# Separate first-trip schedule for the layer-1 stages, with a retimed loop plan and retimed weight-piece staging

A Trainium2 kernel in raw Bass, reviewed for correctness before it was run.

## The reference

~~~python
import numpy as np
import jax
import jax.numpy as jnp
def _softmax(x, axis=-1):
    return jax.nn.softmax(x, axis=axis)
def _gelu(x):
    return jax.nn.gelu(x, approximate=True)
def _silu(x):
    return jax.nn.silu(x)
def _sigmoid(x):
    return jax.nn.sigmoid(x)
def _layernorm(x, axis=-1, eps=1e-05):
    m = jnp.mean(x, axis=axis, keepdims=True)
    v = jnp.var(x, axis=axis, keepdims=True)
    return (x - m) / jnp.sqrt(v + eps)
def _scatter_add(tgt, idx, src, axis=0):
    return tgt.at[idx].add(src)
def _segment_sum(src, seg, n):
    return jax.ops.segment_sum(src, seg, n)
kernel_name = 'mk_seq_postln_d1_jaxref_r4_360aa1'
def setup_inputs(seed: int=0):
    np.random.seed(seed)
    _w = jnp.asarray
    def _L0_attn_setup():
        import math
        import jax, jax.numpy as jnp
        import numpy as np
        EPS_SUM = 1e-07
        EPS_NORM = 1e-12
        def _l2norm(x, axis):
            n = jnp.sqrt(jnp.sum(x * x, axis=axis, keepdims=True))
            return x / jnp.maximum(n, EPS_NORM)
        key = jax.random.key(seed)
        ks = jax.random.split(key, 5)
        b, N, C = (4, 1024, 256)
        x = jax.random.normal(ks[0], (b, N, C), dtype=jnp.float32)
        Wqkv = jax.random.normal(ks[1], (C, 3 * C), dtype=jnp.float32) / math.sqrt(C)
        bqkv = jax.random.normal(ks[2], (3 * C,), dtype=jnp.float32) * 0.01
        Wln = jax.random.normal(ks[3], (C, C), dtype=jnp.float32) / math.sqrt(C)
        bln = jax.random.normal(ks[4], (C,), dtype=jnp.float32) * 0.01
        return {'x': x, 'Wqkv': Wqkv, 'bqkv': bqkv, 'Wln': Wln, 'bln': bln}
    _L0_attn_in = _L0_attn_setup()
    def _L0_ffn_setup():
        import jax, jax.numpy as jnp
        import numpy as np
        B, S, D = (4, 1024, 256)
        E, H = (16, 128)
        key = jax.random.key(seed)
        k0, k1, k2, k3 = jax.random.split(key, 4)
        std = 1.0 / np.sqrt(D)
        input_tensor = jax.random.normal(k0, (B, S, D), dtype=jnp.float32)
        expert_sel = jax.random.normal(k1, (E, D), dtype=jnp.float32) * std
        keys = jax.random.normal(k2, (E, D, H), dtype=jnp.float32) * std
        values = jax.random.normal(k3, (E, H, D), dtype=jnp.float32) * (1.0 / np.sqrt(E * H))
        return {'input_tensor': input_tensor, 'expert_sel': expert_sel, 'keys': keys, 'values': values}
    _L0_ffn_in = _L0_ffn_setup()
    _d = {'L0_attn_x': _L0_attn_in['x'], 'L0_attn_Wqkv': _L0_attn_in['Wqkv'], 'L0_attn_bqkv': _L0_attn_in['bqkv'], 'L0_attn_Wln': _L0_attn_in['Wln'], 'L0_attn_bln': _L0_attn_in['bln'], 'L0_ffn_expert_sel': _L0_ffn_in['expert_sel'], 'L0_ffn_keys': _L0_ffn_in['keys'], 'L0_ffn_values': _L0_ffn_in['values']}
    _x0 = _d['L0_attn_x']
    _d['L0_attn_x'] = jax.random.normal(jax.random.fold_in(jax.random.key(seed), 1), (8, 1024, 256), dtype=_x0.dtype)
    del _x0
    return _d
def reference(L0_attn_x, L0_attn_Wqkv, L0_attn_bqkv, L0_attn_Wln, L0_attn_bln, L0_ffn_expert_sel, L0_ffn_keys, L0_ffn_values):
    def _L0_attn_ref(x, Wqkv, bqkv, Wln, bln):
        import math
        import jax, jax.numpy as jnp
        import numpy as np
        EPS_SUM = 1e-07
        EPS_NORM = 1e-12
        def _l2norm(x, axis):
            n = jnp.sqrt(jnp.sum(x * x, axis=axis, keepdims=True))
            return x / jnp.maximum(n, EPS_NORM)
        b, N, C = x.shape
        qkv = x @ Wqkv + bqkv
        q, k, v = jnp.split(qkv, 3, axis=2)
        q = q - q.mean(axis=2, keepdims=True)
        k = k - k.mean(axis=2, keepdims=True)
        q2 = q * q
        k2 = k * k
        q2 = q2 / (q2.sum(axis=2, keepdims=True) + EPS_SUM)
        q2 = _l2norm(q2, axis=-1)
        k2 = k2 / (k2.sum(axis=2, keepdims=True) + EPS_SUM)
        k2 = _l2norm(k2, axis=-2)
        kv = jnp.einsum('bnc,bnd->bcd', k2, v)
        t2 = jnp.einsum('bnc,bcd->bnd', q2, kv) / math.sqrt(N)
        return (v + t2) @ Wln + bln
    def _L0_ffn_ref(input_tensor, expert_sel, keys, values):
        import jax, jax.numpy as jnp
        import numpy as np
        B, S, D = (4, 1024, 256)
        E, H = (16, 128)
        sel = jax.nn.sigmoid(jnp.einsum('bsd,ed->bse', input_tensor, expert_sel))
        scores = jax.nn.relu(jnp.einsum('bsd,edh->bseh', input_tensor, keys))
        out = jnp.einsum('bseh,ehv,bse->bsv', scores, values, sel)
        return out
    x = L0_attn_x
    x = _layernorm(x + _L0_attn_ref(x, L0_attn_Wqkv, L0_attn_bqkv, L0_attn_Wln, L0_attn_bln), axis=-1)
    x = _layernorm(x + _L0_ffn_ref(x, L0_ffn_expert_sel, L0_ffn_keys, L0_ffn_values), axis=-1)
    return x
_drawn_inputs = setup_inputs
def setup_inputs(seed=0):
    import zlib
    import numpy as np
    out = dict(_drawn_inputs(seed))
    spreads = {}
    factors = {'L0_attn_bln': 8.0}
    for name, (base, spread) in spreads.items():
        noise = np.random.default_rng([zlib.crc32(name.encode()), seed]).standard_normal(out[name].shape)
        drawn = base * np.exp(spread * noise) if base else spread * noise
        out[name] = jnp.asarray(drawn.astype(out[name].dtype))
    for name, factor in factors.items():
        out[name] = (out[name] * factor).astype(out[name].dtype)
    return out
~~~

## The kernel before

This version passed the check below.

Parts that the change does not touch are left out, as marked.

~~~python
from contextlib import ExitStack
import concourse.bass as bass
from concourse import mybir
F32 = mybir.dt.float32
F32R = mybir.dt.float32r
ALU = mybir.AluOpType
ACT = mybir.ActivationFunctionType
AX_X = mybir.AxisListType.X
P = 128
B, N, C = 8, 1024, 256
E, H = 16, 128
M = C // P
T = N // P
GT = 4
GN = GT * P
G = T // GT
STEPS = G * E
LAG = 1
LOW = 32
EPS_SUM = 1e-7
EPS_NORM = 1e-12
EPS_LN = 1e-5
LIFT = 2.0 ** 20
WPIECES = 8
WPIECE = 2 * M * E * H // WPIECES
PLAN = {
    0: [("QT", 2)], 1: [("QT", 3)], 2: [("OT", 0)], 3: [("OT", 1), ("Y", 4)],
    4: [("Y", 5), ("XT", 4)], 5: [("Y", 6), ("XT", 5)], 6: [("Y", 7), ("XT", 6)],
    7: [("XT", 7), ("QK", 0)], 8: [("QK", 1)], 9: [("GG", 0), ("LG", 1)], 10: [("QK", 2), ("GG", 1)],
    11: [("QK", 3)], 12: [("GG", 2)], 13: [("QK", 4), ("GG", 3)], 14: [("QK", 5)], 15: [("GG", 4)],
    16: [("QK", 6), ("GG", 5)], 17: [("QK", 7)], 18: [("OT", 0), ("GG", 6)],
    19: [("OT", 1), ("GG", 7), ("KS", 0)], 21: [("QT", 0), ("KV", 0)], 22: [("QT", 1), ("Y", 0)],
    23: [("Y", 1), ("XT", 0)], 24: [("Y", 2), ("XT", 1)], 25: [("Y", 3), ("XT", 2)], 26: [("XT", 3)],
    28: [("LG", 0)],
}
RING_KINDS = ("QT", "Y", "XT", "LG", "OT", "KS", "KV")
SPLIT_XT = {4: 0, 8: 1}
SPLIT_X = {5: 0, 10: 1, 13: 2, 16: 3}
BIAS_X = {9: 0, 14: 1, 28: 2, 29: 3}
SCALE_Q = {19: (0,), 20: (1,), 21: (2, 3), 30: (4, 5), 31: (6, 7)}
FIRST_STEP = min(SPLIT_XT)
LAST_STEPS = 5
PIECE_STEPS = ((-1, 9), (-1, 12), (-1, 15), (-1, 17), (0, 1), (0, 3), (0, 5), (0, 7))
PIECE_LOADS = ((-1, 15), (-1, 16), (-1, 18), (-1, 19), (0, 2), (0, 3))
def batch_offset(kind, a):
    if kind in ("Y", "XT"):
        return int(a < GT)
    if kind == "QT":
        return int(a < T // 4)
    if kind == "LG":
        return 1 - a
    return 1
def stages(it, s):
    out = []
    for kind, a in PLAN.get(s, ()):
        if kind == "OT":
            g = 0 if s >= E else -1
            if 0 <= G * it + g < G * B:
                out.append((kind, a, g))
        elif 0 <= it + batch_offset(kind, a) < B:
            out.append((kind, a, batch_offset(kind, a)))
    return out
def ring_uses():
    return [(it, s, kind, a, off) for it in range(-1, B + 1) for s in range(STEPS)
            if not (it < 0 and s < FIRST_STEP) for kind, a, off in stages(it, s) if kind in RING_KINDS]
RING = ring_uses()
RING_AT = {u[:4]: n for n, u in enumerate(RING)}
def build_program(nc, x, xT, wqk, wvT, wln, b_qk, b_v, b_ln, esel, keys, values, ident_in, out):
    with ExitStack() as ctx:
        def sb(name, shape, dt=F32):
            return ctx.enter_context(nc.sbuf_tensor(name, shape, dt))
        def bank(name):
            return ctx.enter_context(nc.psum_tensor(name, [P, 512], F32))
        def sem(name):
            return ctx.enter_context(nc.semaphore(name))
        keys_h, keys_l = sb("keys_h", [P, E, M, H], F32R), sb("keys_l", [P, E, M, H], F32R)
        vals_h, vals_l = sb("vals_h", [P, E, C], F32R), sb("vals_l", [P, E, C], F32R)
        wqk_h, wqk_l = sb("wqk_h", [P, M, 2 * C], F32R), sb("wqk_l", [P, M, 2 * C], F32R)
        wvl_h, wvl_l = sb("wvl_h", [P, M, C], F32R), sb("wvl_l", [P, M, C], F32R)
        esel_h, esel_hl = sb("esel_h", [P, M, P], F32R), sb("esel_hl", [P, M, P], F32R)
        qk_bias = sb("qk_bias", [P, 2 * C])
        bvl = sb("bvl", [P, C])
# ... lines 83 to 174 left out
        def at_least(eng, sm, count):
            if not isinstance(count, int) or count > 0:
                eng.wait_ge(sm, count)
        def stand_at(eng, sm, count):
            at_least(eng, sm, count)
            if not isinstance(count, int):
                eng.sem_inc(stood, 1)
        def ring_place(it, s, kind, a):
# ... lines 183 to 197 left out
        def planned(it, s, kinds):
            return [(k, a, off) for k, a, off in stages(it if isinstance(it, int) else 1, s) if k in kinds]
        def has(it, off, lo=0):
            return not isinstance(it, int) or lo <= it + off < B
        def run(eng, step):
            for s in range(FIRST_STEP, STEPS):
                step(-1, s)
            for s in range(STEPS):
# ... lines 206 to 211 left out
            for s in range(LAST_STEPS):
                step(B, s)
        def it_is(it, s, first):
            return isinstance(it, int) and it < 0 and s == first
        def step_exists(it, s, lag=0):
            return not isinstance(it, int) or 0 <= it * STEPS + s - lag < B * STEPS
        def step_no(it, s, lag=0):
            return it * STEPS + (s - lag)
# ... lines 220 to 226 left out
        def first_group(it, g):
            return isinstance(it, int) and it == 0 and g == 0
        block = ctx.enter_context(nc.Block())
        @block.sync
        def _(sp):
# ... lines 232 to 264 left out
            def step(it, s):
                if isinstance(it, int) and (it, s) in PIECE_LOADS:
                    i = 2 + PIECE_LOADS.index((it, s))
                    sp.wait_ge(piece_lo, i - 1)
                    load_piece(i)
                if s == 0 and has(it, 1):
                    load_half(it, 0)
                if s == 7 and has(it, 1) and not (isinstance(it, int) and it < 0):
                    load_half(it, 1)
                for kind, a, off in planned(it, s, ("LG", "OT")):
                    if kind == "LG":
                        move_rows(it, off, a)
                    else:
                        store_pair(it, off, a)
            run(sp, step)
# ... lines 280 to 282 left out
        def _(pool):
# ... lines 284 to 291 left out
            for i in range(WPIECES):
                if PIECE_STEPS[i][0] < 0:
                    weights_lo(i)
            def spread_group(grp):
                pool.wait_ge(rows_in, grp * 64 + 64)
                for e in range(E):
                    stand_at(pool, gate_applied, grp * E + (e - 1))
                    i, j = divmod(e, 4)
                    nc.gpsimd.partition_broadcast(sel_all[:, e % 2], sel_rows[32 * i:32 * i + 1, j],
                                                  P).then_inc(sel_spread, 1)
                    if isinstance(grp, int) and grp == 0 and (0, e - 2) in PIECE_STEPS:
                        i = PIECE_STEPS.index((0, e - 2))
                        pool.wait_ge(sel_spread, e + 1)
                        weights_lo(i)
                        pool.wait_ge(piece_lo, i + 1)
            pool.wait_ge(setup_dve, 4)
            spread_group(0)
            with pool.Fori(1, B * G) as grp:
                spread_group(grp)
        @block.scalar
        def _(act):
            def copy(dst, src, **kw):
                return nc.scalar.activation(dst, src, ACT.Copy, **kw)
            def setup_hi():
                act.wait_ge(setup_dve, 3)
                copy(wqk_h[:], wqk_raw.rearrange("p m a c -> p m (a c)")).then_inc(setup_act, 1)
                act.wait_ge(setup_pe, 1)
                copy(wvl_h[:].rearrange("p m c -> p (m c)"), down_bank[0][:]).then_inc(setup_act, 1)
                act.wait_ge(constants_set, 4)
                act.wait_ge(small_in, 64)
                copy(esel_hl[:, :, 0:E], esel_raw[:])
                copy(esel_h[:, :, 0:E], esel_raw[:]).then_inc(setup_act, 1)
            def weights_hi(i):
                act.wait_ge(piece_in[i % 2], 16 * (i // 2 + 1))
                copy(piece(i, 0), w_stage[i % 2]).then_inc(piece_hi, 1)
            def split_hi(it, s):
                if s in SPLIT_XT and has(it, 1):
                    h = SPLIT_XT[s]
                    at_least(act, xT_in, (it + 1) * (16 * G) + 16 * (h + 1))
                    at_least(act, y_projected, tile(it, GT * h + GT - 1))
                    copy(xT_h[:, h], xT_raw[:]).then_inc(xT_hi, 1)
                if s in SPLIT_X and has(it, 1):
                    i = SPLIT_X[s]
                    at_least(act, x_in[i // 2], (it + 1) * 16 + 16)
                    at_least(act, g_added, tile(it + 1, 2 * i - 1))
                    copy(x_h[:], x_raw[:, 2 * i:2 * i + 2]).then_inc(x_hi, 1)
            def squares(b, t):
                n = tile(b, t)
                act.wait_ge(qk_biased, n)
                at_least(act, q_transposed, pair(b - 1, t // 2))
                at_least(act, q_scale_set, b)
                nc.scalar.activation(q2[:, t], qk[:, 0:C], ACT.Square,
                                     accum_out=q_sum[:, t:t + 1]).then_inc(q_squared, 1)
                at_least(act, k_summed, n - 2)
                nc.scalar.activation(k2[:, t % 2], qk[:, C:2 * C], ACT.Square,
                                     accum_out=k_sum[:, t % 2:t % 2 + 1]).then_inc(k_squared, 1)
                act.wait_ge(q_squared, n)
                nc.scalar.activation(qk[:, 0:C], q2[:, t], ACT.Square,
                                     accum_out=q4_sum[:, t:t + 1]).then_inc(q_fourth, 1)
            def k_normalised_hi(b, t):
                n = tile(b, t)
                act.wait_ge(k_scaled, n)
                at_least(act, g_added, n - 2)
                at_least(act, kv_projected, b)
                copy(k2_h[:, t % 2], k2[:, t % 2], scale=k_scale[:, t % 2:t % 2 + 1]).then_inc(k_hi, 1)
                at_least(act, k4_summed, n - 1)
                nc.scalar.activation(k4[:], k2[:, t % 2], ACT.Square,
                                     scale=k_scale[:, t % 2:t % 2 + 1]).then_inc(k_fourth, 1)
            def early(it, s):
                for kind, t, off in planned(it, s - 1, ("QK", "KS", "LG")):
                    if kind == "LG":
                        act.wait_ge(logits_summed, half(it + off, t))
                        nc.scalar.activation(sel[:], sel[:], ACT.Sigmoid).then_inc(sel_made, 1)
                    elif kind == "QK":
                        k_normalised_hi(it + off, t)
                        if t == T - 1:
                            act.wait_ge(q_lifted, it + off + 1)
                            nc.scalar.activation(q_root[:], q4_lifted[:], ACT.Sqrt).then_inc(q_rooted, 1)
                    else:
                        act.wait_ge(cols_copied, it + off + 1)
                        nc.scalar.activation(col_norm[:], col_sums[:, 0:M], ACT.Sqrt).then_inc(cols_rooted, 1)
            def late(it, s):
                for kind, a, off in planned(it, s - 1, ("OT",)):
                    n = out_pair(it, off, a)
                    act.wait_ge(z_shift_made, n)
                    for i in range(2):
                        nc.scalar.activation(z[:, a, i], z[:, a, i], ACT.Identity, bias=z_shift[:, a, i:i + 1],
                                             scale=z_rstd[:, a, i:i + 1]).then_inc(out_made, 1)
                for kind, a, off in planned(it, s, ("QK", "GG", "KV", "QT", "Y", "XT", "LG", "OT")):
                    b = it + off
                    if kind == "QK":
                        squares(b, a)
                    elif kind == "GG" and a == T - 1:
                        act.wait_ge(g_added, tile(b, a))
                        copy(gT_h[:].rearrange("p m c -> p (m c)"), g_bank[:]).then_inc(g_hi, 1)
                    elif kind == "KV":
                        for m in range(M):
                            act.wait_ge(kv_summed, b * M + m + 1)
                            act.wait_ge(cols_scaled, b + 1)
                            at_least(act, y_projected, b * T)
                            copy(kvw_h[:, m], kvw[:, m], scale=col_scale[:, m, 0:1]).then_inc(kv_hi, 1)
                    elif kind == "QT":
                        act.wait_ge(q_transposed, pair(b, a))
                        at_least(act, y_projected, tile(b, 2 * a - 3))
                        copy(qT_h[:, a % 2].rearrange("p t m n -> p (t m n)"),
                             ring_of(it, s, kind, a)[:]).then_inc(qT_hi, 1)
                    elif kind == "Y":
                        act.wait_ge(y_aggregated, tile(b, a))
                        nc.scalar.activation(y_std[:, a % 2:a % 2 + 1], y_mv[:, a % 2, 1:2], ACT.Sqrt,
                                             bias=eps_ln[:]).then_inc(y_rooted, 1)
                    elif kind == "XT":
                        g, i = divmod(a, GT)
                        act.wait_ge(x1_transposed, tile(b, a))
                        at_least(act, up_made, (b - 1) * STEPS + (g + 1) * E)
                        copy(x1T_h[:, g, :, i * P:(i + 1) * P],
                             ring_of(it, s, kind, a)[:, 0:C].rearrange("p (m n) -> p m n", m=M)
                             ).then_inc(x1T_hi, 1)
                    elif kind == "LG":
                        act.wait_ge(logits_made, half(b, a))
                        at_least(act, rows_in, b * (64 * G) + 64 * a)
                        copy(sel[:], ring_of(it, s, kind, a)[LOW:LOW + E, :]).then_inc(logits_low, 1)
                    elif kind == "OT":
                        n = out_pair(it, off, a)
                        act.wait_ge(z_aggregated, 2 * n)
                        nc.scalar.activation(z_std[:, a], z_mv[:, a, :, 1], ACT.Sqrt,
                                             bias=eps_ln[:]).then_inc(z_rooted, 1)
            def step(it, s):
# ... lines 419 to 425 left out
                split_hi(it, s)
                if it_is(it, s, 4):
                    setup_hi()
                if isinstance(it, int) and (it, s) in PIECE_STEPS:
                    weights_hi(PIECE_STEPS.index((it, s)))
                if (s - LAG) % E == E - 1 and step_exists(it, s, LAG):
                    f = step_no(it, s, LAG)
                    grp = 2 * it + ((s - LAG) // E)
# ... lines 434 to 441 left out
        def _(dve):
            V = nc.vector
# ... lines 444 to 455 left out
            for a in range(2):
                last = V.tensor_scalar(qk_bias[:, a * C:(a + 1) * C], bqk_raw[:, a], wqk_mean[:, 4 + a:5 + a],
                                       None, ALU.subtract)
            last.then_inc(setup_dve, 1)
            def setup_qk():
                dve.wait_ge(setup_act, 1)
                V.tensor_tensor(wqk_l[:], wqk_raw.rearrange("p m a c -> p m (a c)"), wqk_h[:].bitcast(F32),
                                ALU.subtract).then_inc(setup_dve, 1)
                dve.wait_ge(small_in, 64)
                dve.wait_ge(constants_set, 4)
                for m in range(M):
                    last = V.tensor_scalar(bv_wide[:, m], ones[:], bv_col[:, m:m + 1], None, ALU.mult)
                last.then_inc(setup_dve, 1)
                dve.wait_ge(setup_act, 2)
                V.tensor_tensor(wvl_l[:].rearrange("p m c -> p (m c)"), down_bank[0][:],
                                wvl_h[:].bitcast(F32).rearrange("p m c -> p (m c)"),
                                ALU.subtract).then_inc(setup_dve, 1)
            def setup_rest():
                dve.wait_ge(setup_pe, 2)
                V.tensor_copy(bvl[:], down_bank[1][:, 0:C]).then_inc(setup_dve, 1)
                dve.wait_ge(setup_dve, 8)
                V.tensor_tensor(out_bias[:], bvl[:], bln_raw, ALU.add).then_inc(setup_dve, 1)
                dve.wait_ge(setup_act, 3)
                V.tensor_tensor(esel_hl[:, :, LOW:LOW + E], esel_raw[:], esel_h[:, :, 0:E].bitcast(F32),
                                ALU.subtract).then_inc(setup_dve, 1)
                dve.wait_ge(setup_dve, 10)
            def split_lo(it, s):
                if s - 1 in SPLIT_XT and has(it, 1):
                    h = SPLIT_XT[s - 1]
                    dve.wait_ge(xT_hi, half(it + 1, h))
                    V.tensor_tensor(xT_l[:, h], xT_raw[:], xT_h[:, h].bitcast(F32),
                                    ALU.subtract).then_inc(xT_lo, 1)
                if s - 1 in SPLIT_X and has(it, 1):
                    i = SPLIT_X[s - 1]
                    pair_x = x_raw[:, 2 * i:2 * i + 2]
                    dve.wait_ge(x_hi, pair(it + 1, i))
                    V.tensor_tensor(x_l[:], pair_x, x_h[:].bitcast(F32), ALU.subtract).then_inc(x_lo, 1)
                if s in BIAS_X and has(it, 1):
                    i = BIAS_X[s]
                    pair_x = x_raw[:, 2 * i:2 * i + 2]
                    dve.wait_ge(x_lo, pair(it + 1, i))
                    V.tensor_tensor(pair_x, pair_x, out_bias[:].unsqueeze(1).broadcast_to((P, 2, C)),
                                    ALU.add).then_inc(x_biased, 1)
            def layer_norm(dst, src, mv, rstd):
                return V.tensor_scalar(dst, src, mv[:, 0:1], rstd, ALU.subtract, ALU.mult)
            def early(it, s):
                for kind, a, off in planned(it, s - 1, ("QK", "GG", "KS", "KV", "QT", "Y", "XT", "OT")):
                    b = it + off
                    if kind == "QK":
                        dve.wait_ge(k_squared, tile(b, a))
                        V.tensor_scalar(k_sum_eps[:, a % 2:a % 2 + 1], k_sum[:, a % 2:a % 2 + 1], EPS_SUM,
                                        None, ALU.add).then_inc(k_eps, 1)
                        dve.wait_ge(k_eps, tile(b, a))
                        V.reciprocal(k_scale[:, a % 2:a % 2 + 1],
                                     k_sum_eps[:, a % 2:a % 2 + 1]).then_inc(k_scaled, 1)
                        if a == T - 1:
                            dve.wait_ge(q_fourth, tile(b, a))
                            V.tensor_scalar(q4_lifted[:], q4_sum[:], LIFT * LIFT, 1e-30, ALU.mult,
                                            ALU.max).then_inc(q_lifted, 1)
                            V.tensor_scalar(q_floor[:], q_sum[:], EPS_SUM, EPS_NORM * LIFT, ALU.add,
                                            ALU.mult).then_inc(q_floored, 1)
                    elif kind == "GG" and a == T - 1:
                        dve.wait_ge(g_hi, b + 1)
                        V.tensor_tensor(gT_l[:].rearrange("p m c -> p (m c)"), g_bank[:],
                                        gT_h[:].bitcast(F32).rearrange("p m c -> p (m c)"),
                                        ALU.subtract).then_inc(g_lo, 1)
                    elif kind == "KS":
                        dve.wait_ge(cols_rooted, b + 1)
                        V.reciprocal(col_scale[:], col_norm[:]).then_inc(cols_inverted, 1)
                        dve.wait_ge(cols_inverted, b + 1)
                        V.tensor_scalar(col_scale[:], col_scale[:], float(N) ** -0.5, None,
                                        ALU.mult).then_inc(cols_scaled, 1)
                    elif kind == "KV":
                        for m in range(M):
                            dve.wait_ge(kv_hi, b * M + m + 1)
                            V.scalar_tensor_tensor(out=kvw_l[:, m], in0=kvw[:, m], scalar=col_scale[:, m, 0:1],
                                                   in1=kvw_h[:, m].bitcast(F32), op0=ALU.mult,
                                                   op1=ALU.subtract).then_inc(kv_lo, 1)
                    elif kind == "QT":
                        dve.wait_ge(qT_hi, pair(b, a))
                        V.tensor_tensor(qT_l[:, a % 2].rearrange("p t m n -> p (t m n)"),
# ... lines 537 to 539 left out
                    elif kind == "Y":
# ... lines 541 to 544 left out
                        layer_norm(x1[:, a], y[:, a % 2], y_mv[:, a % 2],
                                   y_rstd[:, a % 2:a % 2 + 1]).then_inc(x1_made, 1)
                    elif kind == "XT":
                        g, i = divmod(a, GT)
                        dve.wait_ge(x1T_hi, tile(b, a))
                        V.tensor_tensor(x1T_l[:, g, :, i * P:(i + 1) * P],
                                        ring_of(it, s - 1, kind, a)[:, 0:C].rearrange("p (m n) -> p m n", m=M),
                                        x1T_h[:, g, :, i * P:(i + 1) * P].bitcast(F32),
                                        ALU.subtract).then_inc(x1T_lo, 1)
                    elif kind == "OT":
                        n = out_pair(it, off, a)
                        dve.wait_ge(z_rooted, n)
# ... lines 557 to 561 left out
            def late(it, s):
                for kind, a, off in planned(it, s, ("QK",)):
                    dve.wait_ge(qk_projected, tile(it + off, a))
                    at_least(dve, q_fourth, tile(it + off, a) - 1)
                    V.tensor_tensor(qk[:], qk_bank[:], qk_bias[:], ALU.add).then_inc(qk_biased, 1)
                for kind, a, off in planned(it, s - 1, ("QK",)):
                    n = tile(it + off, a)
                    p = a % 2
# ... lines 570 to 573 left out
                    if a == 0:
                        at_least(dve, cols_summed, it + off)
                        V.tensor_scalar(k2_total[:], k2[:, p], k_scale[:, p:p + 1], None,
                                        ALU.mult).then_inc(k_summed, 1)
                    else:
                        dve.wait_ge(k_summed, n - 1)
                        V.scalar_tensor_tensor(out=k2_total[:], in0=k2[:, p], scalar=k_scale[:, p:p + 1],
                                               in1=k2_total[:], op0=ALU.mult, op1=ALU.add).then_inc(k_summed, 1)
                    dve.wait_ge(k_fourth, n)
                    if a == 0:
                        V.tensor_copy(k4_total[:], k4[:]).then_inc(k4_summed, 1)
                    else:
                        dve.wait_ge(k4_summed, n - 1)
                        V.tensor_tensor(k4_total[:], k4_total[:], k4[:], ALU.add).then_inc(k4_summed, 1)
                    if a == T - 1:
# ... lines 589 to 593 left out
                        V.reciprocal(q_scale[:], q_root[:]).then_inc(q_scale_set, 1)
                for kind, a, off in planned(it, s, ("KS", "KV", "Y", "LG", "OT")):
                    b = it + off
                    if kind == "KS":
                        dve.wait_ge(cols_summed, b + 1)
                        sums = ring_of(it, s, kind, a)
                        V.tensor_scalar(col_sums[:, 0:M].rearrange("p a b -> p (a b)"), sums[:, 0:2 * M],
                                        EPS_NORM ** 2, None, ALU.max)
                        V.tensor_copy(col_sums[:, M:2 * M].rearrange("p a b -> p (a b)"),
                                      sums[:, 2 * M:4 * M]).then_inc(cols_copied, 1)
                    elif kind == "KV":
                        dve.wait_ge(kv_projected, b + 1)
                        for m in range(M):
                            V.scalar_tensor_tensor(out=kvw[:, m], in0=bvl[:], scalar=col_sums[:, M + m, 0:1],
                                                   in1=ring_of(it, s, kind, a)[:, m * C:(m + 1) * C],
                                                   op0=ALU.mult, op1=ALU.add).then_inc(kv_summed, 1)
                    elif kind == "LG":
                        dve.wait_ge(logits_low, half(b, a))
                        V.tensor_tensor(sel[:], ring_of(it, s, kind, a)[0:E, :], sel[:],
                                        ALU.add).then_inc(logits_summed, 1)
                    elif kind == "Y":
                        n = tile(b, a)
                        dve.wait_ge(y_projected, n)
                        dve.wait_ge(x_biased, pair(b, a // 2))
                        V.tensor_tensor(y[:, a % 2], ring_of(it, s, kind, a)[:, 0:C], x_raw[:, a],
                                        ALU.add).then_inc(y_added, 1)
                        dve.wait_ge(y_added, n)
                        V.bn_stats(y_stats[:, a % 2], y[:, a % 2]).then_inc(y_stated, 1)
                        stand_at(dve, y_stated, n)
                        V.bn_aggr(y_mv[:, a % 2], y_stats[:, a % 2]).then_inc(y_aggregated, 1)
                    elif kind == "OT":
                        n = out_pair(it, off, a)
                        t = GT * (off % G) + 2 * a
                        dve.wait_ge(o_transposed, n)
                        at_least(dve, stored[a], it * (16 * G) + off * 16)
                        if isinstance(it, int) and it == 0:
                            dve.wait_ge(piece_lo, WPIECES)
                        V.tensor_tensor(z[:, a].rearrange("p t c -> p (t c)"), ring_of(it, s, kind, a)[:],
                                        x1[:, t:t + 2].rearrange("p t c -> p (t c)"),
                                        ALU.add).then_inc(z_added, 1)
                        dve.wait_ge(z_added, n)
                        for i in range(2):
                            V.bn_stats(z_stats[:, a, i], z[:, a, i]).then_inc(z_stated, 1)
                        for i in range(2):
                            stand_at(dve, z_stated, 2 * n - 1 + i)
                            V.bn_aggr(z_mv[:, a, i], z_stats[:, a, i]).then_inc(z_aggregated, 1)
                if s in SCALE_Q and has(it, 1):
                    for t in SCALE_Q[s]:
                        dve.wait_ge(q_scale_set, it + 2)
                        V.tensor_scalar(q2[:, t], q2[:, t], q_scale[:, t:t + 1], LIFT, ALU.mult,
                                        ALU.mult).then_inc(q_scaled, 1)
            def step(it, s):
                early(it, s)
                if it_is(it, s, 9):
                    setup_rest()
                split_lo(it, s)
                if it_is(it, s, 5):
                    setup_qk()
                if step_exists(it, s):
                    f = step_no(it, s)
                    dve.wait_ge(up_made, f + 1)
                    dve.wait_ge(sel_spread, f + 1)
                    at_least(dve, gated_lo, f)
                    V.scalar_tensor_tensor(out=gated[:], in0=up_bank[s % 2][:], scalar=0.0,
                                           in1=sel_all[:, s % 2], op0=ALU.max,
                                           op1=ALU.mult).then_inc(gate_applied, 1)
                late(it, s)
                if step_exists(it, s):
                    dve.wait_ge(gated_hi, f + 1)
                    V.tensor_tensor(gated_l[:, s % 2], gated[:],
                                    gated_h[:, s % 2].bitcast(F32), ALU.subtract).then_inc(gated_lo, 1)
            run(dve, step)
        @block.tensor
        def _(pe):
            mm = nc.tensor.matmul
            def product(dst, pairs, start, stop=True, **kw):
                n = 3 * len(pairs)
                i = 0
                for (lh, ll), (rh, rl) in pairs:
                    for lhs, rhs in ((lh, rh), (lh, rl), (ll, rh)):
                        last = mm(dst, lhs, rhs, start=start and i == 0, stop=stop and i == n - 1, **kw)
                        i += 1
                return last
# ... lines 677 to 686 left out
            ALL = slice(None)
            def layer1(it, s):
                for kind, a, off in planned(it, s, ("QK", "GG", "KS", "KV", "QT", "Y", "XT", "LG", "OT")):
                    b = it + off
                    if kind in RING_KINDS:
                        bk, read, count = ring_place(it, s, kind, a)
                        if read is not None:
                            at_least(pe, read, count)
                    if kind == "QK":
                        h, i = divmod(a, GT)
                        pe.wait_ge(xT_lo, half(b, h))
                        at_least(pe, qk_biased, tile(b, a) - 1)
                        product(qk_bank[:], [(both(xT_h, xT_l, ALL, h, m, slice(i * P, (i + 1) * P)),
                                              both(wqk_h, wqk_l, ALL, m, ALL)) for m in range(M)],
                                start=True).then_inc(qk_projected, 1)
                    elif kind == "GG":
                        pe.wait_ge(k_lo, tile(b, a))
                        pe.wait_ge(x_lo, pair(b, a // 2))
                        if a == 0:
                            at_least(pe, g_lo, b)
                        for m in range(M):
                            last = product(g_bank[:, m * C:(m + 1) * C],
                                           [(both(x_h, x_l, ALL, a % 2, slice(m * P, (m + 1) * P)),
                                             both(k2_h, k2_l, ALL, a % 2, ALL))],
                                           start=(a == 0 and m == 0), stop=(a == T - 1),
                                           skip_group_check=True)
                        last.then_inc(g_added, 1)
                    elif kind == "KS":
                        pe.wait_ge(k_summed, tile(b, T - 1))
                        pe.wait_ge(k4_summed, tile(b, T - 1))
# ... lines 717 to 721 left out
                        last.then_inc(cols_summed, 1)
                    elif kind == "KV":
                        pe.wait_ge(g_lo, b + 1)
                        for c in range(M):
# ... lines 726 to 728 left out
                        last.then_inc(kv_projected, 1)
                    elif kind == "QT":
                        pe.wait_ge(q_scaled, tile(b, 2 * a + 1))
                        for i in range(2):
# ... lines 733 to 737 left out
                    elif kind == "Y":
# ... lines 739 to 741 left out
                        product(bk[:, 0:C],
# ... lines 743 to 746 left out
                                start=True).then_inc(y_projected, 1)
                    elif kind == "XT":
                        pe.wait_ge(x1_made, tile(b, a))
                        for m in range(M):
                            last = nc.tensor.transpose(bk[:, m * P:(m + 1) * P], x1[:, a, m * P:(m + 1) * P],
                                                       ident[:])
                        last.then_inc(x1_transposed, 1)
                    elif kind == "LG":
                        pe.wait_ge(x1T_lo, tile(b, GT * a + GT - 1))
                        for m in range(M):
                            mm(bk[:], esel_hl[:, m], x1T_h[:, a, m], start=(m == 0), stop=False)
                            last = mm(bk[:], esel_h[:, m], x1T_l[:, a, m], start=False, stop=(m == M - 1))
                        last.then_inc(logits_made, 1)
                    elif kind == "OT":
                        n = out_pair(it, off, a)
                        pe.wait_ge(o_copied, n - a - 1 + M)
                        for i in range(2):
                            for m in range(M):
                                j = (i * M + m) * P
                                t = 2 * a + i
                                last = nc.tensor.transpose(bk[:, j:j + P], oT[:, m, t * P:(t + 1) * P], ident[:])
                        last.then_inc(o_transposed, 1)
            def step(it, s):
                if step_exists(it, s):
                    g, e = divmod(s, E)
                    f = step_no(it, s)
                    if e == 0:
                        pe.wait_ge(x1T_lo, tile(it, GT * g + GT - 1))
                    if first_group(it, g) and e % (E // 4) == 0:
                        pe.wait_ge(piece_lo, 2 * (e // 4) + 1)
                    at_least(pe, gate_applied, f - 1)
                    product(up_bank[s % 2][:], [(both(keys_h, keys_l, ALL, e, m, ALL),
                                                 both(x1T_h, x1T_l, ALL, g, m, ALL)) for m in range(M)],
                            start=True).then_inc(up_made, 1)
                layer1(it, s)
                if it_is(it, s, 7):
                    pe.wait_ge(setup_dve, 6)
                    for m in range(M):
                        last = mm(down_bank[1][:, 0:C], bv_wide[:, m], wln_raw[:, m], start=(m == 0),
                                  stop=(m == M - 1))
                    last.then_inc(setup_pe, 1)
                if it_is(it, s, 20):
                    pe.wait_ge(setup_dve, 10)
                if step_exists(it, s, LAG):
                    e = (s - LAG) % E
                    f = step_no(it, s, LAG)
                    grp = 2 * it + (s - LAG) // E
                    pe.wait_ge(gated_lo, f + 1)
                    if first_group(it, (s - LAG) // E) and e % (E // 4) == 0:
                        pe.wait_ge(piece_lo, 2 * (e // 4) + 2)
                    if e == 0:
                        at_least(pe, o_copied, M * grp)
                    for c in range(M):
                        r = (s - LAG) % 2
                        last = product(down_bank[c][:], [(both(vals_h, vals_l, ALL, e, slice(c * P, (c + 1) * P)),
                                                          both(gated_h, gated_l, ALL, r, ALL))],
                                       start=(e == 0), stop=(e == E - 1))
                    last.then_inc(down_made, 1)
            run(pe, step)
def kernel(**inputs):
    import numpy as np
    import concourse.bacc as bacc
    from concourse.bass_utils import run_bass_kernel_spmd
    def given(name):
        return np.asarray(inputs["L0_" + name])
    def chunked(w):
        return w.reshape(-1, P, w.shape[-1]).transpose(1, 0, 2)
    x = given("attn_x")
    w = given("attn_Wqkv")
# ... lines 816 to 832 left out
    aps = [nc.dram_tensor("in_" + name, a.shape, mybir.dt.from_np(a.dtype), kind="ExternalInput").ap()
           for name, a in arrays.items()]
    out = nc.dram_tensor("out", (B, N, C), F32, kind="ExternalOutput").ap()
# ... lines 836 to 839 left out
~~~

## The change

The change replaces the single stage plan with two: `LOOP` for the trips that overlap the expert loop, and a denser `FIRST` for trip -1, which has no expert work to hide behind. `schedule(it)` selects the plan, the splits, the bias steps and the q-scaling steps. The weight pieces are moved around the denser prologue, and a few loop stages move one step later to ease the dependency chain.

~~~diff
--- before.py
+++ after.py
@@ -22,38 +22,51 @@
 EPS_LN = 1e-5
 LIFT = 2.0 ** 20
 WPIECES = 8
 WPIECE = 2 * M * E * H // WPIECES
-PLAN = {
-    0: [("QT", 2)], 1: [("QT", 3)], 2: [("OT", 0)], 3: [("OT", 1), ("Y", 4)],
-    4: [("Y", 5), ("XT", 4)], 5: [("Y", 6), ("XT", 5)], 6: [("Y", 7), ("XT", 6)],
-    7: [("XT", 7), ("QK", 0)], 8: [("QK", 1)], 9: [("GG", 0), ("LG", 1)], 10: [("QK", 2), ("GG", 1)],
-    11: [("QK", 3)], 12: [("GG", 2)], 13: [("QK", 4), ("GG", 3)], 14: [("QK", 5)], 15: [("GG", 4)],
-    16: [("QK", 6), ("GG", 5)], 17: [("QK", 7)], 18: [("OT", 0), ("GG", 6)],
-    19: [("OT", 1), ("GG", 7), ("KS", 0)], 21: [("QT", 0), ("KV", 0)], 22: [("QT", 1), ("Y", 0)],
-    23: [("Y", 1), ("XT", 0)], 24: [("Y", 2), ("XT", 1)], 25: [("Y", 3), ("XT", 2)], 26: [("XT", 3)],
-    28: [("LG", 0)],
-}
+LOOP = dict(
+    plan={
+        0: [("QT", 2)], 1: [("QT", 3)], 2: [("OT", 0)], 3: [("OT", 1), ("Y", 4)],
+        4: [("Y", 5)], 5: [("Y", 6), ("XT", 4)], 6: [("Y", 7), ("XT", 5)],
+        7: [("XT", 6), ("QK", 0)], 8: [("XT", 7), ("QK", 1)], 9: [("GG", 0)], 10: [("QK", 2), ("GG", 1), ("LG", 1)],
+        11: [("QK", 3)], 12: [("GG", 2)], 13: [("QK", 4), ("GG", 3)], 14: [("QK", 5)], 15: [("GG", 4)],
+        16: [("QK", 6), ("GG", 5)], 17: [("QK", 7)], 18: [("OT", 0), ("GG", 6)],
+        19: [("GG", 7), ("KS", 0)], 20: [("OT", 1)], 21: [("QT", 0), ("KV", 0)], 22: [("QT", 1)], 23: [("Y", 0)],
+        24: [("Y", 1), ("XT", 0)], 25: [("Y", 2), ("XT", 1)], 26: [("Y", 3), ("XT", 2)], 27: [("XT", 3)],
+        28: [("LG", 0)],
+    },
+    split_xT={4: 0, 8: 1},
+    split_x={5: 0, 10: 1, 13: 2, 16: 3},
+    bias_x={9: 0, 14: 1, 28: 2, 29: 3},
+    scale_q={19: (0,), 20: (1,), 21: (2, 3), 30: (4, 5), 31: (6, 7)})
+FIRST = dict(
+    plan={
+        7: [("QK", 0)], 8: [("QK", 1)], 9: [("QK", 2), ("GG", 0)], 10: [("QK", 3), ("GG", 1)],
+        11: [("QK", 4), ("GG", 2)], 12: [("QK", 5), ("GG", 3)], 13: [("QK", 6), ("GG", 4)],
+        14: [("QK", 7), ("GG", 5)], 15: [("GG", 6)], 16: [("GG", 7), ("KS", 0)], 17: [("KV", 0), ("QT", 0)],
+        18: [("QT", 1)], 19: [("Y", 0)], 20: [("Y", 1), ("XT", 0)], 21: [("Y", 2), ("XT", 1)],
+        22: [("Y", 3), ("XT", 2)], 23: [("XT", 3)], 24: [("LG", 0)],
+    },
+    split_xT={4: 0, 9: 1}, split_x={5: 0, 9: 1, 11: 2, 13: 3}, bias_x={16: 0, 17: 1, 27: 2, 28: 3},
+    scale_q={16: (0, 1), 17: (2, 3), 25: (4, 5, 6, 7)})
 RING_KINDS = ("QT", "Y", "XT", "LG", "OT", "KS", "KV")
-SPLIT_XT = {4: 0, 8: 1}
-SPLIT_X = {5: 0, 10: 1, 13: 2, 16: 3}
-BIAS_X = {9: 0, 14: 1, 28: 2, 29: 3}
-SCALE_Q = {19: (0,), 20: (1,), 21: (2, 3), 30: (4, 5), 31: (6, 7)}
-FIRST_STEP = min(SPLIT_XT)
+FIRST_STEP = min(FIRST["split_xT"])
 LAST_STEPS = 5
-PIECE_STEPS = ((-1, 9), (-1, 12), (-1, 15), (-1, 17), (0, 1), (0, 3), (0, 5), (0, 7))
-PIECE_LOADS = ((-1, 15), (-1, 16), (-1, 18), (-1, 19), (0, 2), (0, 3))
+PIECE_STEPS = ((-1, 9), (-1, 12), (-1, 20), (-1, 22), (0, 1), (0, 3), (0, 5), (0, 7))
+PIECE_LOADS = ((-1, 15), (-1, 16), (-1, 23), (-1, 23), (0, 2), (0, 3))
 def batch_offset(kind, a):
     if kind in ("Y", "XT"):
         return int(a < GT)
     if kind == "QT":
         return int(a < T // 4)
     if kind == "LG":
         return 1 - a
     return 1
+def schedule(it):
+    return FIRST if isinstance(it, int) and it < 0 else LOOP
 def stages(it, s):
     out = []
-    for kind, a in PLAN.get(s, ()):
+    for kind, a in schedule(it)["plan"].get(s, ()):
         if kind == "OT":
             g = 0 if s >= E else -1
             if 0 <= G * it + g < G * B:
                 out.append((kind, a, g))
@@ -324,15 +337,16 @@
             def weights_hi(i):
                 act.wait_ge(piece_in[i % 2], 16 * (i // 2 + 1))
                 copy(piece(i, 0), w_stage[i % 2]).then_inc(piece_hi, 1)
             def split_hi(it, s):
-                if s in SPLIT_XT and has(it, 1):
-                    h = SPLIT_XT[s]
+                sch = schedule(it)
+                if s in sch["split_xT"] and has(it, 1):
+                    h = sch["split_xT"][s]
                     at_least(act, xT_in, (it + 1) * (16 * G) + 16 * (h + 1))
                     at_least(act, y_projected, tile(it, GT * h + GT - 1))
                     copy(xT_h[:, h], xT_raw[:]).then_inc(xT_hi, 1)
-                if s in SPLIT_X and has(it, 1):
-                    i = SPLIT_X[s]
+                if s in sch["split_x"] and has(it, 1):
+                    i = sch["split_x"][s]
                     at_least(act, x_in[i // 2], (it + 1) * 16 + 16)
                     at_least(act, g_added, tile(it + 1, 2 * i - 1))
                     copy(x_h[:], x_raw[:, 2 * i:2 * i + 2]).then_inc(x_hi, 1)
             def squares(b, t):
@@ -479,20 +493,21 @@
                 V.tensor_tensor(esel_hl[:, :, LOW:LOW + E], esel_raw[:], esel_h[:, :, 0:E].bitcast(F32),
                                 ALU.subtract).then_inc(setup_dve, 1)
                 dve.wait_ge(setup_dve, 10)
             def split_lo(it, s):
-                if s - 1 in SPLIT_XT and has(it, 1):
-                    h = SPLIT_XT[s - 1]
+                sch = schedule(it)
+                if s - 1 in sch["split_xT"] and has(it, 1):
+                    h = sch["split_xT"][s - 1]
                     dve.wait_ge(xT_hi, half(it + 1, h))
                     V.tensor_tensor(xT_l[:, h], xT_raw[:], xT_h[:, h].bitcast(F32),
                                     ALU.subtract).then_inc(xT_lo, 1)
-                if s - 1 in SPLIT_X and has(it, 1):
-                    i = SPLIT_X[s - 1]
+                if s - 1 in sch["split_x"] and has(it, 1):
+                    i = sch["split_x"][s - 1]
                     pair_x = x_raw[:, 2 * i:2 * i + 2]
                     dve.wait_ge(x_hi, pair(it + 1, i))
                     V.tensor_tensor(x_l[:], pair_x, x_h[:].bitcast(F32), ALU.subtract).then_inc(x_lo, 1)
-                if s in BIAS_X and has(it, 1):
-                    i = BIAS_X[s]
+                if s in sch["bias_x"] and has(it, 1):
+                    i = sch["bias_x"][s]
                     pair_x = x_raw[:, 2 * i:2 * i + 2]
                     dve.wait_ge(x_lo, pair(it + 1, i))
                     V.tensor_tensor(pair_x, pair_x, out_bias[:].unsqueeze(1).broadcast_to((P, 2, C)),
                                     ALU.add).then_inc(x_biased, 1)
@@ -636,10 +651,10 @@
                             V.bn_stats(z_stats[:, a, i], z[:, a, i]).then_inc(z_stated, 1)
                         for i in range(2):
                             stand_at(dve, z_stated, 2 * n - 1 + i)
                             V.bn_aggr(z_mv[:, a, i], z_stats[:, a, i]).then_inc(z_aggregated, 1)
-                if s in SCALE_Q and has(it, 1):
-                    for t in SCALE_Q[s]:
+                if s in schedule(it)["scale_q"] and has(it, 1):
+                    for t in schedule(it)["scale_q"][s]:
                         dve.wait_ge(q_scale_set, it + 2)
                         V.tensor_scalar(q2[:, t], q2[:, t], q_scale[:, t:t + 1], LIFT, ALU.mult,
                                         ALU.mult).then_inc(q_scaled, 1)
             def step(it, s):
@@ -784,9 +799,9 @@
                     for m in range(M):
                         last = mm(down_bank[1][:, 0:C], bv_wide[:, m], wln_raw[:, m], start=(m == 0),
                                   stop=(m == M - 1))
                     last.then_inc(setup_pe, 1)
-                if it_is(it, s, 20):
+                if it_is(it, s, 15):
                     pe.wait_ge(setup_dve, 10)
                 if step_exists(it, s, LAG):
                     e = (s - LAG) % E
                     f = step_no(it, s, LAG)
~~~

## The check

The check is the build for the chip, then a run in the instruction-level simulator with its race detector on. The run must end, and the outputs must be finite and agree with the reference within bounds. The ways it can end:

A. it passes
B. a data race: two accesses to the same memory (SBUF, PSUM or DRAM) that nothing orders, a PSUM bank conflict among them
C. a semaphore race: a wait that different increments can meet, or an increment or clear that is not ordered with a wait and can change what the wait sees
D. deadlock or hang: instructions wait on each other for ever, whether the build finds the cycle, the simulator stops, or the run times out
E. NaN or inf turns up in an output or on the way
F. wrong values: finite, but they differ from the reference by more than the check allows
G. a read of memory that was never written or still holds another tile's data, or an access out of bounds
H. the build refuses the kernel: no space, an operand or instruction that the hardware rules do not allow, or a check of the builder such as low-precision accumulation
I. the chip stops the program with an error

## The review, before the run

**Weight pieces: loads against waits.** This is the place that deserves the least trust. There are eight pieces and two stage buffers, and pieces 0 and 1 are loaded outside the step function. The others come from `if isinstance(it, int) and (it, s) in PIECE_LOADS:` followed by `i = 2 + PIECE_LOADS.index((it, s))`.

The new tuple is `((-1, 15), (-1, 16), (-1, 23), (-1, 23), (0, 2), (0, 3))`. It holds `(-1, 23)` twice. SP visits step (-1, 23) once, and `index` returns the first match, 2, so it issues `load_piece(4)`. Index 3, which is piece 5, is never produced.

The loads issued are therefore 2, 3, 4, 6 and 7. The old tuple had six distinct entries and loaded all of 2 to 7.

- **ACT:** At (0, 3), which is `PIECE_STEPS` index 5, ACT runs `weights_hi(5)`. It waits for `piece_in[1]` to reach `16 * (5 // 2 + 1)` = 48. Only pieces 1 and 3 have fed that semaphore, so it stands at 32.
- **SP:** The next odd load is piece 7, at (0, 3). It first does `sp.wait_ge(piece_lo, i - 1)`, which needs `piece_lo >= 6`.
- **Pool:** `piece_lo` rises by one per piece. `weights_lo(5)` needs the high part of piece 5, which ACT has not made. `piece_lo` stops at 5.

ACT waits for a third odd load. SP will not issue one until piece 5 is split, and Pool waits on ACT. ACT is in order, so `gated_hi`, `gated_lo` and then PE stop behind it.

Piece 6 at (0, 2) needs `piece_lo >= 5`, which pieces 0 to 4 supply, and its `piece_in[0]` count is right. It does not help, because it feeds the other semaphore.

**Does anything fail sooner in trip -1?**
- `x_h` reuse: `split_x` at 9, 11 and 13 waits `g_added` 2, 4 and 6, made by PE at steps 10, 12 and 14. Those PE steps need only DVE steps 9, 11 and 13 and the ACT work ahead of each split. No cycle.
- `xT_raw` half 1 is split at 9 and its low part made at 10. `QK 4` at PE step 11 waits `xT_lo`. Safe.
- q scaling: `QK 7` is at 14 and `q_scale_set` comes at 15. Scaling at 16 and 17 feeds `QT 0` at 17 and `QT 1` at 18 (`q_scaled` 2 and 4). Safe.
- `KS` at 16 needs `k_summed` and `k4_summed` at 8, both done in DVE step 15. `KV` at 17 needs `g_lo` 1, made in DVE early 17 from ACT late 16. Safe.
- `col_sums`: DVE waits `cols_rooted` in early 17 before `KV` reads it in late 17. That wait covers `cols_copied`.
- `setup_dve >= 10` on PE moves from step 20 to 15. It still precedes `KV` at 17 and follows `setup_rest` at 9.
- Ring banks: trip -1 still has 13 uses, trip 0 has 26 and later trips 28. `RING` is rebuilt from the new plans and PE waits on `ring_place`. `KV` now precedes `QT 0`, which the rebuilt order accounts for.
- `bias_x` keeps the pair order 0, 1, 2, 3, each after its `x_lo`; `Y 0` at 19 finds pair 0 biased.

**Loop retiming.** `XT`, `LG 1`, `OT 1` and `Y` move later with their semaphore orders kept. No stage sits at step 31, so second halves looked up through `s - 1` are not lost. `OT` in the last trip stays at 2 and 3, within `LAST_STEPS = 5`.

**Numerics, layouts and memory.** The arithmetic, shapes and allocations do not change.

The missing load stops the run in trip 0 at step 3, before the first output pair is formed.

A 3%, B 2%, C 1%, D 91%, E 0.5%, F 1%, G 0.5%, H 0.5%, I 0.5%.

Forecast: D

## The result

The version deadlocked.

~~~text
DeadlockException: Deadlock detected!
simulate(): machine quiescent with 13 timeline(s) still parked — deadlock:
  core 0 I-1838: parked on SemWait { wait: SyncWait { sync_type: semaphore, id: 173, ant_name: Some("gated_hi"), wait_mode: sem_ge_imm, wait_value: Some(5), wait_reg: None }, receive_overhead_ns: 7 }
  core 0 I-1840: parked on DeviceAcquire { device: Engine { engine: DVE, component: WAIT_STAGE }, role: OTHER, parts: DeviceParts { mask: 65535, mode: 0 } }
  core 0 I-1842: parked on DeviceAcquire { device: Engine { engine: DVE, component: WAIT_STAGE }, role: OTHER, parts: DeviceParts { mask: 65535, mode: 0 } }
  core 0 I-1844: parked on DeviceAcquire { device: Engine { engine: DVE, component: WAIT_STAGE }, role: OTHER, parts: DeviceParts { mask: 65535, mode: 0 } }
  core 0 I-1847: parked on DeviceAcquire { device: Engine { engine: DVE, component: WAIT_STAGE }, role: OTHER, parts: DeviceParts { mask: 65535, mode: 0 } }
  core 0 I-261: parked on SemWait { wait: SyncWait { sync_type: semaphore, id: 107, ant_name: Some("piece_hi"), wait_mode: sem_ge_imm, wait_value: Some(6), wait_reg: None }, receive_overhead_ns: 35 }
  core 0 I-263: parked on DeviceAcquire { device: Engine { engine: Pool, component: WAIT_STAGE }, role: OTHER, parts: DeviceParts { mask: 65535, mode: 0 } }
  core 0 I-3757: parked on SemWait { wait: SyncWait { sync_type: semaphore, id: 174, ant_name: Some("gated_lo"), wait_mode: sem_ge_imm, wait_value: Some(5), wait_reg: None }, receive_overhead_ns: 12 }
  core 0 I-556: parked on SemWait { wait: SyncWait { sync_type: semaphore, id: 106, ant_name: Some("piece_in1"), wait_mode: sem_ge_imm, wait_value: Some(48), wait_reg: None }, receive_overhead_ns: 8 }
  core 0 I-558: parked on DeviceAcquire { device: Engine { engine: Activation, component: WAIT_STAGE }, role: OTHER, parts: DeviceParts { mask: 65535, mode: 0 } }
  core 0 I-6036: parked on DeviceAcquire { device: Engine { engine: Pool, component: WAIT_STAGE }, role: OTHER, parts: DeviceParts { mask: 65535, mode: 0 } }
  core 0 I-85: parked on SemWait { wait: SyncWait { sync_type: semaphore, id: 108, ant_name: Some("piece_lo"), wait_mode: sem_ge_imm, wait_value: Some(6), wait_reg: None }, receive_overhead_ns: 0 }
  Core 0: SP waits for PL, PL waits for ACT, ACT waits for SP.
  The program has branches, so an instruction said to be still to come may never run.
  Core 0: SP is stuck at I-85 (DMACopy, kernel.py:253): piece_lo (Sem108) is 5 and must be >= 6. PL I-261 (TensorTensor, kernel.py:303) would add 1, but PL is stuck at it; 2 more instructions would add to it.
[cut]
~~~

## The repair

A later version passed the same check. Against the failing version:

~~~diff
--- before.py
+++ after.py
@@ -46,19 +46,19 @@
         18: [("QT", 1)], 19: [("Y", 0)], 20: [("Y", 1), ("XT", 0)], 21: [("Y", 2), ("XT", 1)],
         22: [("Y", 3), ("XT", 2)], 23: [("XT", 3)], 24: [("LG", 0)],
     },
     split_xT={4: 0, 9: 1}, split_x={5: 0, 9: 1, 11: 2, 13: 3}, bias_x={16: 0, 17: 1, 27: 2, 28: 3},
     scale_q={16: (0, 1), 17: (2, 3), 25: (4, 5, 6, 7)})
 RING_KINDS = ("QT", "Y", "XT", "LG", "OT", "KS", "KV")
 FIRST_STEP = min(FIRST["split_xT"])
 LAST_STEPS = 5
 PIECE_STEPS = ((-1, 9), (-1, 12), (-1, 20), (-1, 22), (0, 1), (0, 3), (0, 5), (0, 7))
-PIECE_LOADS = ((-1, 15), (-1, 16), (-1, 23), (-1, 23), (0, 2), (0, 3))
+PIECE_LOADS = ((-1, 15), (-1, 16), (-1, 22), (-1, 23), (0, 2), (0, 3))
 def batch_offset(kind, a):
     if kind in ("Y", "XT"):
         return int(a < GT)
     if kind == "QT":
         return int(a < T // 4)
     if kind == "LG":
         return 1 - a
     return 1
 def schedule(it):
~~~

## Why

**The fault.** `PIECE_LOADS = ((-1, 15), (-1, 16), (-1, 23), (-1, 23), (0, 2), (0, 3))` holds the same step twice. The reader on SP turns a step into a piece number with `i = 2 + PIECE_LOADS.index((it, s))`. SP visits (-1, 23) once, and `index` returns the first match, 2, so `load_piece(4)` is issued. Position 3, which is piece 5, is never looked up. The loads issued in the steps are 2, 3, 4, 6 and 7.

**The places, all in trip 0.**
- ACT at step 3, from `(0, 3)` in `PIECE_STEPS`, runs `weights_hi(5)`. It waits for `piece_in[1]` to reach 16 * (5 // 2 + 1) = 48. Pieces 1 and 3 have brought it to 32. This is I-556, parked on `piece_in1` at 48.
- SP at step 2 passes its load of piece 6, since `piece_lo` is 5. At step 3 it comes to piece 7, the next odd load, behind `sp.wait_ge(piece_lo, i - 1)`, which is 6. This is I-85.
- Pool in `spread_group(0)` at e = 5 matches `(0, e - 2)` and runs `weights_lo(5)`, which needs the sixth increment of `piece_hi`. This is I-261.

ACT waits for SP to issue a third odd load. SP waits for Pool to finish piece 5. Pool waits for ACT to make the high part of piece 5. The tool states the same ring: "SP waits for PL, PL waits for ACT, ACT waits for SP."

**The other two engines follow.** DVE is parked on `gated_hi` at 5, so f + 1 = 5 and f = 4, which is step 4 of trip 0. ACT is still held in step 3. PE is parked on `gated_lo` at 5, which with `LAG = 1` is step 5, and waits for DVE.

**The repair.** One line changes: the first `(-1, 23)` becomes `(-1, 22)`. All six entries are distinct again, so `index` gives 2 at (-1, 22) and 3 at (-1, 23), and pieces 4 and 5 are both loaded. Piece 4 needs `piece_lo` at 3, supplied by piece 2, whose high part ACT makes at (-1, 20). Piece 5 needs 4, supplied by piece 3, made at (-1, 22). Pool runs the low parts of pieces 0 to 3 before its first `spread_group`, so neither load waits on trip 0. `piece_in[1]` then reaches 48 and ACT goes on.

This cures the fault. The missing transfer now exists, and no wait was removed or lowered.

**What has nothing to do with it.** The repair leaves `LOOP`, `FIRST`, `schedule` and the move of `pe.wait_ge(setup_dve, 10)` as they were, and that version passed. The new `PIECE_STEPS` are unchanged too.

**What stays open.** The body of `load_piece` is left out, so its use of `piece_in[i % 2]` is inferred from ACT's wait and the value 48. Making the reader issue every entry that matches a step would, on this reading, also issue the load of piece 5, but that was not run.

## On a chip

It would very likely hang on a chip as well, because the load of piece 5 is absent from the program and the three engines wait on semaphores that nothing left can raise. This rests on the code and on the Trainium skill, "Debugging Trainium Hangs", which lists an unsatisfiable set of semaphore waits as a cause of hangs; no chip run is shown.

## The review in hindsight

The review was right in letter and cause. The deciding step was reading the new tuple together with its reader: "SP visits step (-1, 23) once, and `index` returns the first match, 2, so it issues `load_piece(4)`." It then carried that through to numbers that the tool repeated: `piece_in[1]` short of 48, and `piece_lo` at 5 where 6 is needed.

Its clearing of trip -1 also held, since the engines reached trip 0.

There is one real flaw, with no bearing on the result. The ring count "later trips 28" is not true of the whole run. In trip 7 the stages for batch 8 drop out and 15 uses remain, and the tail trip 8 has two.

## What to carry to other kernels

When a table of steps is read with `index`, or serves as a key, check after every edit that its entries are distinct. A repeated entry loses one of the two without any error: `index` finds only the first, and a dict keeps the value given last. Then list the items that are really issued and compare their increments with each wait, for each of the two stage buffers separately. A missing load may show only later, as a ring of waits among engines whose own lines are correct.
